# A change to a kernel

A Trainium2 kernel in raw Bass. Each change is traced through the code before it is run; then its result is given, and at the end why.

## The reference

~~~python
import numpy as np
import jax
import jax.numpy as jnp
def _softmax(x, axis=-1):
    return jax.nn.softmax(x, axis=axis)
def _gelu(x):
    return jax.nn.gelu(x, approximate=True)
def _silu(x):
    return jax.nn.silu(x)
def _sigmoid(x):
    return jax.nn.sigmoid(x)
def _layernorm(x, axis=-1, eps=1e-5):
    m = jnp.mean(x, axis=axis, keepdims=True)
    v = jnp.var(x, axis=axis, keepdims=True)
    return (x - m) / jnp.sqrt(v + eps)
def _scatter_add(tgt, idx, src, axis=0):
    return tgt.at[idx].add(src)
def _segment_sum(src, seg, n):
    return jax.ops.segment_sum(src, seg, n)
kernel_name = 'mk_conv_preact_d2_conv_nchw32_ba6612'
def setup_inputs(seed: int = 0):
    np.random.seed(seed)
    _w = jnp.asarray
    def _rec_inputs():
        import jax
        import jax.numpy as jnp
        _gk = jax.random.key(seed)
        x = -0.0001546 + 1 * jax.random.normal(jax.random.fold_in(_gk, 1), (8, 32, 512, 512), jnp.float32)
        return x
    x = _rec_inputs()
    def _L0_conv_setup():
        import jax, jax.numpy as jnp
        import numpy as np
        from jax import lax
        S_X = 0.05
        S_W = 0.01
        S_OUT = 0.1
        QMIN, QMAX = (-128.0, 127.0)
        N, C_IN, H, W = (16, 32, 512, 512)
        C_OUT, KH, KW = (32, 3, 3)
        def _quantize(v, scale):
            return jnp.clip(jnp.round(v / scale), QMIN, QMAX)
        key = jax.random.key(seed)
        kx, kw, kb = jax.random.split(key, 3)
        x = jax.random.normal(kx, (N, C_IN, H, W), dtype=jnp.float32)
        weight = jax.random.normal(kw, (C_OUT, C_IN, KH, KW), dtype=jnp.float32) * 0.02
        bias = jax.random.normal(kb, (C_OUT,), dtype=jnp.float32) * 0.1
        return {'x': x, 'weight': weight, 'bias': bias}
    _L0_conv_all = _L0_conv_setup()
    _L0_conv_in = {k: v for k, v in _L0_conv_all.items() if k in ('weight', 'bias', )}
    del _L0_conv_all
    def _L1_conv_setup():
        import jax, jax.numpy as jnp
        import numpy as np
        K = 5
        def _adaptive_pool_matrix(size: int, k: int) -> jnp.ndarray:
            P = np.zeros((k, size), np.float32)
            for i in range(k):
                s = i * size // k
                e = -(-(i + 1) * size // k)
                P[i, s:e] = 1.0 / (e - s)
            return jnp.asarray(P)
        key = jax.random.key(seed)
        k1, k2, k3 = jax.random.split(key, 3)
        B, Cin, Cout, H, W = (8, 32, 32, 256, 256)
        x = jax.random.normal(k1, (B, Cin, H, W), jnp.float32)
        conv_w = jax.random.normal(k2, (Cout, Cin), jnp.float32) * (1.0 / np.sqrt(Cin))
        conv_b = jax.random.normal(k3, (Cout,), jnp.float32) * 0.01
        return {'x': x, 'conv_w': conv_w, 'conv_b': conv_b}
    _L1_conv_all = _L1_conv_setup()
    _L1_conv_in = {k: v for k, v in _L1_conv_all.items() if k in ('conv_w', 'conv_b', )}
    del _L1_conv_all
    return {
        "x": x,
        "L0_conv_weight": _L0_conv_in["weight"],
        "L0_conv_bias": _L0_conv_in["bias"],
        "L1_conv_conv_w": _L1_conv_in["conv_w"],
        "L1_conv_conv_b": _L1_conv_in["conv_b"],
    }
def reference(x, L0_conv_weight, L0_conv_bias, L1_conv_conv_w, L1_conv_conv_b):
    import jax
    import jax.numpy as jnp
    def _L0_conv_ref(x, weight, bias):
        import jax, jax.numpy as jnp
        import numpy as np
        from jax import lax
        S_X = 0.05
        S_W = 0.01
        S_OUT = 0.1
        QMIN, QMAX = (-128.0, 127.0)
        N, C_IN, H, W = (16, 32, 512, 512)
        C_OUT, KH, KW = (32, 3, 3)
        def _quantize(v, scale):
            return jnp.clip(jnp.round(v / scale), QMIN, QMAX)
        x_q = _quantize(x, S_X)
        w_q = _quantize(weight, S_W)
        acc = lax.conv_general_dilated(x_q, w_q, window_strides=(1, 1), padding=((1, 1), (1, 1)), rhs_dilation=(1, 1), dimension_numbers=('NCHW', 'OIHW', 'NCHW'))
        out_fp = acc * (S_X * S_W) + bias[None, :, None, None]
        out_q = jnp.clip(jnp.round(out_fp / S_OUT), QMIN, QMAX)
        return out_q * S_OUT
    def _L1_conv_ref(x, conv_w, conv_b):
        import jax, jax.numpy as jnp
        import numpy as np
        K = 5
        def _adaptive_pool_matrix(size: int, k: int) -> jnp.ndarray:
            P = np.zeros((k, size), np.float32)
            for i in range(k):
                s = i * size // k
                e = -(-(i + 1) * size // k)
                P[i, s:e] = 1.0 / (e - s)
            return jnp.asarray(P)
        B, Cin, H, W = x.shape
        feat = jnp.einsum('bihw,oi->bohw', x, conv_w) + conv_b[None, :, None, None]
        C = feat.shape[1]
        Ph = _adaptive_pool_matrix(H, K)
        Pw = _adaptive_pool_matrix(W, K)
        filt = jnp.einsum('kh,bchw,lw->bckl', Ph, feat, Pw)
        pad = (K - 1) // 2
        if (K - 1) % 2 == 0:
            p = ((pad, pad), (pad, pad))
        else:
            p = ((pad + 1, pad), (pad + 1, pad))
        inp = feat.reshape(1, B * C, H, W)
        w = filt.reshape(B * C, 1, K, K)
        out = jax.lax.conv_general_dilated(inp, w, window_strides=(1, 1), padding=p, dimension_numbers=('NCHW', 'OIHW', 'NCHW'), feature_group_count=B * C)
        return out.reshape(B, C, H, W)
    def _gn(v, G=16, eps=1e-5):
        B_, C_, H_, W_ = v.shape
        g = v.reshape(B_, G, C_ // G, H_, W_)
        m = jnp.mean(g, axis=(2, 3, 4), keepdims=True)
        s = jnp.var(g, axis=(2, 3, 4), keepdims=True)
        return ((g - m) / jnp.sqrt(s + eps)).reshape(v.shape)
    def _ln_c(v, eps=1e-6):
        m = jnp.mean(v, axis=1, keepdims=True)
        s = jnp.var(v, axis=1, keepdims=True)
        return (v - m) / jnp.sqrt(s + eps)
    def _ln_t(v, eps=1e-5):
        m = jnp.mean(v, axis=-1, keepdims=True)
        s = jnp.var(v, axis=-1, keepdims=True)
        return (v - m) / jnp.sqrt(s + eps)
    def _to_tokens(v):
        B_, C_, H_, W_ = v.shape
        return v.reshape(B_, C_, H_ * W_).transpose(0, 2, 1)
    def _from_tokens(t, like):
        B_, C_, H_, W_ = like.shape
        return t.transpose(0, 2, 1).reshape(B_, C_, H_, W_)
    x = x + _L0_conv_ref(_gn(x), L0_conv_weight, L0_conv_bias)
    x = x + _L1_conv_ref(_gn(x), L1_conv_conv_w, L1_conv_conv_b)
    return x
_drawn_inputs = setup_inputs
def setup_inputs(seed=0):
    import zlib
    import numpy as np
    out = dict(_drawn_inputs(seed))
    spreads = {}
    factors = {}
    for name, (base, spread) in spreads.items():
        noise = np.random.default_rng([zlib.crc32(name.encode()), seed]).standard_normal(out[name].shape)
        drawn = base * np.exp(spread * noise) if base else spread * noise
        out[name] = jnp.asarray(drawn.astype(out[name].dtype))
    for name, factor in factors.items():
        out[name] = (out[name] * factor).astype(out[name].dtype)
    return out
~~~

## The kernel

This version passes the check below. Parts that the changes do not touch are left out, as marked.

~~~python
from contextlib import ExitStack
import concourse.bass as bass
from concourse import mybir
ALU = mybir.AluOpType
ACT = mybir.ActivationFunctionType
AX = mybir.AxisListType
F32 = mybir.dt.float32
F16 = mybir.dt.float16
BF16 = mybir.dt.bfloat16
I8 = mybir.dt.int8
P = 128
C = 32
H = W = 512
Q = P // C
GROUP = 2
NBINS = 5
S_X, S_W, S_OUT = 0.05, 0.01, 0.1
EPS = 1e-5
JB = 8
B_CHUNKS = H // 4 // JB
X_SLOTS = 8
# ... lines 22 to 25 left out
ROWS_IN, ROWS_OUT = 64, 60
BLOCKS = -(-H // ROWS_OUT)
HW2 = W // 2
FP = HW2 + 2
STEPS = 8
XR_SLOTS = 3
FS = 64.0
def edges(i):
    return i * H // NBINS, -(-(i + 1) * H // NBINS)
SHARED = [edges(i + 1)[0] for i in range(NBINS - 1)]
# ... lines 36 to 60 left out
def weights_and_masks(nc, ctx, k, w0, b0, w1, b1):
    def tmp(name, shape, dt):
        return ctx.enter_context(nc.sbuf_tensor(name, shape, dt))
# ... lines 64 to 69 left out
    chain = ctx.enter_context(nc.semaphore("weights_chain"))
    n_loads = 0
    with nc.Block() as block:
# ... lines 73 to 82 left out
        def _(pool):
# ... lines 84 to 86 left out
            for q in range(Q):
# ... lines 88 to 96 left out
                pool.affine_select(out=m, in_=m, compare_op=ALU.not_equal, fill=1.0, base=-C * q,
                                   pattern=[[0, Q], [-1, C]], channel_multiplier=1).then_inc(pool_chain, 1)
                n += 1
        @block.scalar
        def _(act):
            act.wait_ge(loaded, 16 * (4 * Q + 1))
            act.activation(w0q[:, :, :], w0f[:, :, :], ACT.Identity, scale=1.0 / S_W).then_inc(quantised, 1)
            act.activation(k.q_bias[:, :], k.b0col[:, :], ACT.Identity, scale=1.0 / S_OUT).then_inc(quantised, 1)
# ... lines 105 to 141 left out
class Counted:
    def __init__(self, nc, ctx):
        self.nc, self.ctx, self.made = nc, ctx, []
    def __call__(self, name):
        s = self.ctx.enter_context(self.nc.semaphore(name))
        self.made.append(s)
        return s
    def start(self, eng):
        for s in self.made:
            eng.sem_inc(s, 1)
def wait(eng, semaphore, n):
    eng.wait_ge(semaphore, n + 1)
class GroupStatistics:
    LINKS = 9
    def __init__(self, nc, ctx, k, sem, name, width, ps):
        def tmp(n):
            return ctx.enter_context(nc.sbuf_tensor(f"{name}_{n}", [P, width], F32))
        self.k, self.ps, self.width = k, ps, width
        self.own_mean, self.mean, self.spread, self.root, self.half, self.rstd = (
            tmp(n) for n in ("own_mean", "mean", "spread", "root", "half", "rstd"))
        self.chain, self.given, self.product_done, self.var_ready, self.root_done = (
            sem(f"{name}_{n}") for n in ("chain", "given", "product_done", "var_ready", "root_done"))
    def link(self, dve, t, n, ins):
        ins.then_inc(self.chain, 1)
        wait(dve, self.chain, t * self.LINKS + n)
    def vector_means(self, dve, t, own):
        dve.tensor_copy(self.own_mean[:, :], own[:, :, 0]).then_inc(self.given, 1)
    def vector_spread(self, dve, t, own):
        wait(dve, self.product_done, t * 2 + 1)
# ... lines 171 to 173 left out
        dve.tensor_tensor(self.spread[:, :], self.spread[:, :], own[:, :, 1], ALU.add).then_inc(self.given, 1)
    def vector_variance(self, dve, t):
        wait(dve, self.product_done, t * 2 + 2)
        dve.tensor_scalar(self.spread[:, :], self.ps[:, 1, 0:self.width], EPS, None, ALU.add).then_inc(self.var_ready, 1)
    def vector_rstd(self, dve, t):
        wait(dve, self.root_done, t + 1)
# ... lines 180 to 184 left out
    def tensor(self, pe, t):
        for i, rhs in enumerate((self.own_mean, self.spread)):
            wait(pe, self.given, t * 2 + i + 1)
            pe.matmul(self.ps[:, i, 0:self.width], self.k.same_group[:, :], rhs[:, :], start=True, stop=True).then_inc(self.product_done, 1)
    def scalar(self, act, t):
        wait(act, self.var_ready, t + 1)
        act.activation(self.root[:, :], self.spread[:, :], ACT.Sqrt).then_inc(self.root_done, 1)
def quantised_conv(nc, nb, k, x, x1, own, sums):
    with ExitStack() as ctx:
        def sb(name, shape, dt):
            return ctx.enter_context(nc.sbuf_tensor(name, shape, dt))
        sem = Counted(nc, ctx)
        N = B_CHUNKS
        xt = sb("b_x", [P, X_SLOTS, JB, W], F32)
# ... lines 199 to 212 left out
        ps = ctx.enter_context(nc.psum_tensor("b_ps", [P, 3, 2, 512], F32))
        ps_g = ctx.enter_context(nc.psum_tensor("b_ps_g", [P, 2, 512], F32))
        x_loaded = [sem(f"b_x_loaded{s}") for s in range(X_SLOTS)]
        x1_stored = [ctx.enter_context(nc.semaphore(f"b_x1_stored{s}")) for s in range(X_SLOTS)]
        starter = sb("b_starter", [P, X_SLOTS], F32)
        stream_loaded = [sem(f"b_stream_loaded{s}") for s in range(2)]
        stream_read = [sem(f"b_stream_read{s}") for s in range(2)]
        first_read = sem("b_first_read")
        rounded = sem("b_rounded")
        cast = sem("b_cast")
        conv_done = sem("b_conv_done")
        out_rounded = sem("b_out_rounded")
        added = sem("b_added")
        scales = sem("b_scales")
        padded = sem("b_padded")
        measured = sem("b_measured")
        chain = sem("b_chain")
        all_taken = sem("b_all_taken")
        aggregated = sem("b_aggregated")
        gs = GroupStatistics(nc, ctx, k, sem, "b_gs", 1, ps_g)
# ... lines 233 to 235 left out
        def wait_stored(eng, s, n):
            eng.wait_ge(x1_stored[s], n + 16)
        xv = x.rearrange("b c (n j r) w -> b n r c j w", j=JB, r=4)
        next_x = x[1:nb, :, :, :].rearrange("b c (n j r) w -> b n r c j w", j=JB, r=4)
        x1v = x1.rearrange("b c (n j r) w -> b n r c j w", j=JB, r=4)
        def loads_at(b, n):
            return (b + 1) * (2 * LOAD) + (0 if n < AHEAD else LOAD if n < AHEAD + X_SLOTS else 2 * LOAD)
        def load_chunk(sp, xv, b, n):
            s = n % X_SLOTS
            for r in range(Q):
                sp.dma_start(xt[C * r:C * r + C, s, :, :], xv[b, n, r, :, :, :]).then_inc(x_loaded[s], 16)
# ... lines 247 to 251 left out
        def _(sp):
            sem.start(sp)
            wait(sp, padded, 1)
            for i, n in enumerate([*range(AHEAD, N), *range(AHEAD)]):
                if i >= X_SLOTS:
                    wait(sp, first_read, i - X_SLOTS + 1)
                load_chunk(sp, xv, 0, n)
            def body(b, more):
                for n in range(N + 1):
                    m = n + X_SLOTS - 3
                    if AHEAD <= m < N:
                        wait_stored(sp, m % X_SLOTS, b * (2 * LOAD) + (LOAD if m >= X_SLOTS else 0))
                        load_chunk(sp, xv, b, m)
                    elif more and N <= m < N + AHEAD:
                        wait_stored(sp, m % X_SLOTS, b * (2 * LOAD) + 2 * LOAD)
                        load_chunk(sp, next_x, b, m - N)
                    if more and n < STREAMED:
                        for h in range(2):
                            wait(sp, stream_read[h], b * STREAMED + n)
# ... lines 271 to 273 left out
            wait(sp, first_read, N - AHEAD)
# ... lines 275 to 278 left out
        def _(act):
            wait(act, padded, 1)
            def round_x(b, n):
                if n == 0:
                    wait(act, scales, b + 1)
                wait(act, x_loaded[n % X_SLOTS], loads_at(b, n))
                wait(act, cast, b * N + n)
                act.activation(x8[:, :, :], xt[:, n % X_SLOTS, :, :], ACT.Identity, bias=shift[:, :],
                               scale=scale[:, :]).then_inc(rounded, 1)
            def widen_x(b, n):
                wait(act, rounded, b * N + n + 1)
                wait(act, conv_done, b * (G * N) + max(0, G * (n - XQ_SLOTS + 1) + 1))
                act.activation(xq[:, n % XQ_SLOTS, :, 1:W + 1], x8[:, :, :], ACT.Identity).then_inc(cast, 1)
            def round_out(b, n, i):
                g = G * n + i
                wait(act, conv_done, b * (G * N) + g + 1)
                if i % 2 == 0:
                    wait(act, added, b * (2 * N) + max(0, g // 2 - 1))
                act.activation(q8[:, i // 2, 2 * (i % 2):2 * (i % 2) + 2, :], ps[:, g % 3, :, :], ACT.Identity,
                               bias=k.q_bias[:, :], scale=S_X * S_W / S_OUT).then_inc(out_rounded, 1)
# ... lines 299 to 317 left out
        def _(pe):
            def body(b, more):
                for n in range(N):
                    for i in range(G):
                        g = G * n + i
                        wait(pe, out_rounded, b * (G * N) + max(0, g - 2))
                        if i == 0:
                            wait(pe, cast, b * N + n + 1)
                        if i == G - 1 and n < N - 1:
                            wait(pe, cast, b * N + n + 2)
                        for j in range(2):
# ... lines 329 to 341 left out
                            last = inner(2, False, True)
                        last.then_inc(conv_done, 1)
# ... lines 344 to 350 left out
        def _(dve):
            for s in range(XQ_SLOTS):
                dve.memset(xq[:, s, :, 0:1], 0.0)
                last = dve.memset(xq[:, s, :, W + 1:W + 2], 0.0)
            last.then_inc(padded, 1)
            TAIL = 2 + 2 * NSEG + 1
            def take(tile, n, j0, rows):
                for j in range(rows):
                    last = dve.bn_stats(st_x[:, n * JB + j0 + j, :], tile[:, j, :])
                return last
            def means(t):
                dve.bn_aggr(mv_x[:, 0, :], st_x[:, :, :]).then_inc(aggregated, 1)
                wait(dve, aggregated, t + 1)
                gs.vector_means(dve, t, mv_x)
            def new_scales(t):
                gs.vector_rstd(dve, t)
                gs.link(dve, t, 9, dve.tensor_scalar(scale[:, :], gs.rstd[:, :], 1.0 / S_X, None, ALU.mult))
                dve.scalar_tensor_tensor(shift[:, :], gs.mean[:, :], -1.0, scale[:, :], ALU.mult, ALU.mult).then_inc(scales, 1)
            def body(b, more):
                tail = [0]
                def link(ins):
                    tail[0] += 1
                    ins.then_inc(chain, 1)
                    wait(dve, chain, b * TAIL + tail[0])
                for n in range(N):
                    s = n % X_SLOTS
                    for m in TAKEN[n] if more else ():
                        if m < RESIDENT:
                            wait(dve, x_loaded[m], loads_at(b + 1, m))
                            last = take(xt[:, m, :, :], m, 0, JB)
                        else:
                            for h in range(2):
                                wait(dve, stream_loaded[h], b * (STREAMED * LOAD) + (m - RESIDENT + 1) * LOAD)
                                take(xs[:, h, :, :], m, JB // 2 * h, JB // 2).then_inc(stream_read[h], 1)
                    if more and n == N - 2:
                        last.then_inc(all_taken, 1)
                        wait(dve, all_taken, b + 1)
                        dve.memset(gate[:, :], 0.0)
                        means(b + 1)
                    for h in range(2):
                        g = 2 * n + h
                        wait(dve, out_rounded, b * (G * N) + 2 * g + 2)
                        rows = xt[:, s, 4 * h:4 * h + 4, :]
                        dve.scalar_tensor_tensor(rows, q8[:, h, :, :], S_OUT, rows, ALU.mult, ALU.add).then_inc(added, 1)
# ... lines 395 to 398 left out
                    wait(dve, added, b * (2 * N) + 2 * n + 2)
# ... lines 400 to 405 left out
                    for i in range(0, NBINS - 1, 2):
                        lo, step = SHARED[i], SHARED[i + 1] - SHARED[i]
                        last = dve.tensor_copy(cols[:, i:i + 2, n * JB:(n + 1) * JB],
                                               xt[:, s, :, lo:lo + step + 1:step].rearrange("p j i -> p i j"))
                    last.then_inc(measured, 1)
                    if more and n == N - 2:
                        gs.vector_variance(dve, b + 1)
                wait(dve, measured, b * N + N)
# ... lines 414 to 425 left out
            for i, n in enumerate([*range(AHEAD, N), *range(AHEAD)]):
                wait(dve, x_loaded[n % X_SLOTS], LOAD * (i // X_SLOTS + 1))
                last = take(xt[:, n % X_SLOTS, :, :], n, 0, JB).then_inc(first_read, 1)
            wait(dve, first_read, N)
# ... lines 430 to 437 left out
        def _(pool):
            def body(b):
                for n in range(N):
                    s = n % X_SLOTS
                    wait(pool, measured, b * N + n + 1)
                    for r in range(Q):
                        pool.dma_start(x1v[b, n, r, :, :, :], xt[C * r:C * r + C, s, :, :]).then_inc(x1_stored[s], 16)
# ... lines 445 to 450 left out
def statistics_of_x1(nc, nb, k, own, mean, rstd):
    with ExitStack() as ctx:
        sem = Counted(nc, ctx)
        ps = ctx.enter_context(nc.psum_tensor("s_ps", [P, 2, 512], F32))
        gs = GroupStatistics(nc, ctx, k, sem, "s_gs", nb, ps)
        kept = sem("s_kept")
        block = ctx.enter_context(nc.Block())
        @block.sync
        def _(sp):
            sem.start(sp)
# ... lines 461 to 467 left out
        def _(dve):
# ... lines 469 to 474 left out
            wait(dve, kept, 1)
def filters(nc, nb, k, sums, mean, rstd, table_d, bias_d):
    lots = -(-nb // 4)
    with ExitStack() as ctx:
        def sb(name, shape, dt=F32):
            return ctx.enter_context(nc.sbuf_tensor(name, shape, dt))
        def sem(name):
            return ctx.enter_context(nc.semaphore(name))
# ... lines 483 to 490 left out
        bsplit = sb("f_bsplit", [1, nb, 2, 16, C], F16)
        ps = ctx.enter_context(nc.psum_tensor("f_ps", [P, 3, 512], F32))
        chain, bins_ready, products, scaled, tables_ready, stored = (
            sem(n) for n in ("f_chain", "f_bins_ready", "f_products", "f_scaled", "f_tables_ready", "f_stored"))
        block = ctx.enter_context(nc.Block())
        @block.tensor
        def _(pe):
# ... lines 498 to 501 left out
            for b in range(nb):
                col, lot = C * (b % 4), b // 4
                pe.matmul(ps[col:col + C, 1, 32 * lot:32 * lot + 25], k.w1t[0:C, :], pooled[0:C, b, :], start=True, stop=True)
            for b in range(nb):
                last = pe.matmul(ps[0:1, 2, C * b:C * b + C], mr[0:C, b:b + 1], k.w1t[0:C, :], start=True, stop=True)
            last.then_inc(products, 1)
        @block.vector
        def _(dve):
# ... lines 510 to 515 left out
            for i in range(NBINS):
                link(dve.tensor_copy(rows[:, :, i, :], sums[:, :, 2 * i, :]))
                if i < NBINS - 1:
                    link(dve.scalar_tensor_tensor(rows[:, :, i, :], sums[:, :, 2 * i + 1, :], k.below[:, i:i + 1],
                                                  rows[:, :, i, :], ALU.mult, ALU.add))
                if i > 0:
                    link(dve.scalar_tensor_tensor(rows[:, :, i, :], sums[:, :, 2 * i - 1, :], k.above[:, i - 1:i],
                                                  rows[:, :, i, :], ALU.mult, ALU.add))
            link(dve.tensor_copy(bins[:, :, :, :], rows[:, :, :, 0:NBINS]))
            link(dve.tensor_tensor(bins[:, :, :, 0:NBINS - 1], bins[:, :, :, 0:NBINS - 1], rows[:, :, :, NBINS:], ALU.add))
            dve.tensor_tensor(bins[:, :, :, 1:NBINS], bins[:, :, :, 1:NBINS], rows[:, :, :, NBINS:], ALU.add).then_inc(bins_ready, 1)
            dve.wait_ge(products, 1)
            for b in range(nb):
                link(dve.tensor_tensor(pooled[:, b, :], ps[:, 0, 25 * b:25 * b + 25],
                                       k.bin_weight[:, :, :].rearrange("p i l -> p (i l)"), ALU.mult))
                link(dve.tensor_scalar(pooled[:, b, :], pooled[:, b, :], mean[:, b:b + 1], rstd[:, b:b + 1],
                                       ALU.subtract, ALU.mult))
            dve.tensor_tensor(mr[:, :], mean[:, :], rstd[:, :], ALU.mult).then_inc(scaled, 1)
            dve.wait_ge(products, 2)
            for lot in range(lots):
                n = min(4, nb - 4 * lot) * C
                link(dve.tensor_scalar(fl[0:n, lot, :], ps[0:n, 1, 32 * lot:32 * lot + 25], FS, k.b1col[0:n, :], ALU.mult, ALU.add))
                link(dve.tensor_copy(split[0:n, lot, 0, :], fl[0:n, lot, :]))
                link(dve.tensor_tensor(split[0:n, lot, 1, :], fl[0:n, lot, :], split[0:n, lot, 0, :], ALU.subtract))
                v = split[0:n, lot, :, :].rearrange("p t (k l) -> p t k l", k=NBINS)
                for u in range(NBINS):
                    for p_in in range(2):
                        for p_out in range(2):
                            ds = [d for d in range(3) if 0 <= 2 * (d - 1) + p_in - p_out + 2 < NBINS]
                            l0 = 2 * (ds[0] - 1) + p_in - p_out + 2
                            last = dve.tensor_copy(table[0:n, lot, p_in, :, ds[0]:ds[-1] + 1, p_out, ROWS_IN - NBINS + 1 + u],
                                                   v[:, :, NBINS - 1 - u, l0:l0 + 2 * len(ds) - 1:2])
                link(last)
            for b in range(nb):
                link(dve.tensor_tensor(brow[0:1, b, :], k.b1row[0:1, :], ps[0:1, 2, C * b:C * b + C], ALU.subtract))
            link(dve.tensor_copy(bsplit[0:1, :, 0, 0, :], brow[0:1, :, :]))
            link(dve.tensor_tensor(bsplit[0:1, :, 1, 0, :], brow[0:1, :, :], bsplit[0:1, :, 0, 0, :], ALU.subtract))
            n = 1
            while n < 16:
                for t in range(2):
                    link(dve.tensor_copy(bsplit[0:1, :, t, n:2 * n, :], bsplit[0:1, :, t, 0:n, :]))
                n *= 2
            dve.nop().then_inc(tables_ready, 1)
        @block.sync
        def _(sp):
            sp.wait_ge(tables_ready, 1)
            for lot in range(lots):
                n = min(4, nb - 4 * lot)
                for a in range(2):
                    sp.dma_start(table_d[4 * lot:4 * lot + n, a, :, :, :].rearrange("b o t m -> b o (t m)"),
                                 table[0:n * C, lot, a, :, :, :, :].rearrange("p t d e m -> p (t d e m)")).then_inc(stored, 16)
            sp.dma_start(bias_d.rearrange("(a b) t n -> a (b t n)", a=1),
                         bsplit[0:1, :, :, :, :].rearrange("p b t r o -> p (b t r o)")).then_inc(stored, 16)
            sp.wait_ge(stored, 16 * (2 * lots + 1))
def depthwise(nc, nb, k, x1, rstd, table_d, bias_d, out):
# ... lines 571 to 592 stand in the diff
        N = BLOCKS
        TILES = N * STEPS
        assert TILES % XR_SLOTS == 0
        last_rows = H - ROWS_OUT * (N - 1)
        def valid(i):
            return (2 if i == 0 else 0), min(ROWS_IN, H + 2 - ROWS_OUT * i)
# ... lines 599 to 775 stand in the diff
    table_d = nc.dram_tensor("table_scratch", [nb, 2, C, 2, P * 6], F16).ap()
    bias_d = nc.dram_tensor("bias_scratch", [nb, 2, 512], F16).ap()
    with ExitStack() as ctx:
        def sb(name, shape, dt):
            return ctx.enter_context(nc.sbuf_tensor(name, shape, dt))
        k = Consts()
        k.same_group = sb("same_group", [P, P], F32)
        k.same_channel = sb("same_channel", [P, P], F32)
        k.w0main = sb("w0main", [P, 3, Q, C], BF16)
        k.w0edge = sb("w0edge", [P, 3, C], BF16)
        k.w1t = sb("w1t", [P, C], F32)
        k.wf = sb("w1_diag", [P, Q, C], F32)
        k.wh = sb("w1_high", [P, Q, C], F16)
        k.wl = sb("w1_low", [P, Q, C], F16)
        k.b0col = sb("b0col", [P, 1], F32)
        k.q_bias = sb("q_bias", [P, 1], F32)
        k.b1col = sb("b1col", [P, 1], F32)
        k.b1row = sb("b1row", [1, C], F32)
        k.below = sb("below", [P, NBINS - 1], F32)
        k.above = sb("above", [P, NBINS - 1], F32)
        k.bin_weight = sb("bin_weight", [P, NBINS, NBINS], F32)
        k.inside = sb("inside", [P, 3, 2, ROWS_IN], F16)
        own = sb("own", [P, nb, 2], F32)
        mean = sb("mean", [P, nb], F32)
        rstd = sb("rstd", [P, nb], F32)
        with ExitStack() as tmp:
            weights_and_masks(nc, tmp, k, w0, b0, w1, b1)
        with nc.sbuf_tensor("sums", [P, nb, NSEG, 2 * NBINS - 1], F32) as sums:
            quantised_conv(nc, nb, k, x, x1, own, sums)
            statistics_of_x1(nc, nb, k, own, mean, rstd)
            filters(nc, nb, k, sums, mean, rstd, table_d, bias_d)
        depthwise(nc, nb, k, x1, rstd, table_d, bias_d, out)
_INS = ["x", "L0_conv_weight", "L0_conv_bias", "L1_conv_conv_w", "L1_conv_conv_b"]
_OUTS = [((8, 32, 512, 512), "float32")]
def kernel(**inputs):
    import numpy as _np
    import concourse.bacc as _bacc
    from concourse import mybir as _mybir
    from concourse.bass_utils import run_bass_kernel_spmd as _run
    nc = _bacc.Bacc("TRN2", target_bir_lowering=False, num_devices=1)
    arrays, args = {}, []
    for name in _INS:
        a = _np.ascontiguousarray(inputs[name])
        arrays[f"in_{name}_dram"] = a
        args.append(nc.dram_tensor(f"in_{name}_dram", a.shape, _mybir.dt.from_np(a.dtype), kind="ExternalInput").ap())
    for i, (shape, dtype) in enumerate(_OUTS):
        dt = _mybir.dt.from_np(_np.dtype(dtype))
        args.append(nc.dram_tensor(f"out_{i}_dram", shape, dt, kind="ExternalOutput").ap())
    conv_preact_2(nc, *args)
    r = _run(nc, [arrays], core_ids=[0])
    got = tuple(r.results[0][f"out_{i}_dram"] for i in range(len(_OUTS)))
    return got[0]
~~~

## The check

Each version is built for the chip and then run in the instruction-level simulator with its race detector on. The run must end, and the outputs must be finite and agree with the reference within bounds. A version can fail by a data race, a semaphore race, a deadlock, NaN or inf, wrong values, a read of memory that it has not written, or a refusal by the build. The simulator fills memory that was never written with NaN and refuses most reads of bytes that still belong to an earlier tile. The race detector takes semaphore waits and drains, with what follows from them, as order. Queue order serves between TensorE's matmuls and transposes, except in the row-tile case below; on another engine it does not order a compute instruction's write after an earlier compute instruction's read, whatever the distance. It also counts as data races, when nothing orders them, two engines on one PSUM bank and 32-partition quadrant, reads included; two matmuls from different row tiles of one tiling mode into one bank and quadrant; and two Pool instructions in which different Q7 cores both read or both write the same 16 partitions, the cores being counted from each operand's start partition. A wait on an engine's compute instruction covers its earlier compute instructions. Most reads of SBUF or PSUM bytes last written under another tensor's name are refused, padding included.

## Change 1, to the kernel above

~~~diff
--- before.py
+++ after.py
@@ -571,22 +571,24 @@
     with ExitStack() as ctx:
         def sb(name, shape, dt):
             return ctx.enter_context(nc.sbuf_tensor(name, shape, dt))
-        def sem(name):
-            return ctx.enter_context(nc.semaphore(name))
+        sem = Counted(nc, ctx)
         xt = sb("c_x", [P, ROWS_IN, P], F32)
         z = sb("c_z", [P, 2, 2, 2, ROWS_IN, ROWS_IN // 2], F16)
         feat = sb("c_feat", [P, 2, 2, C, FP], F16)
         tt = sb("c_tt", [P, C, 2, 3, 2 * ROWS_IN], F16)
         xr = sb("c_xr", [P, XR_SLOTS, 4, W], F32)
-        bias = sb("c_bias", [P, 512], F16)
+        bias = sb("c_bias", [P, 2, 512], F16)
         rs = sb("c_rs", [P, 1], F32)
         cps = ctx.enter_context(nc.psum_tensor("c_cps", [P, 2, 8, P], F32))
         tps = ctx.enter_context(nc.psum_tensor("c_tps", [P, 2, 4, HW2], F32))
         x1_loaded, bias_loaded = sem("c_x1_loaded"), sem("c_bias_loaded")
         t_loaded = [sem(f"c_t_loaded{i}") for i in range(4)]
         xr_loaded = [sem(f"c_xr_loaded{i}") for i in range(XR_SLOTS)]
-        stored = [sem(f"c_stored{i}") for i in range(XR_SLOTS)]
-        zero_rows, cleared, rs_ready = sem("c_zero_rows"), sem("c_cleared"), sem("c_rs_ready")
+        stored = [ctx.enter_context(nc.semaphore(f"c_stored{i}")) for i in range(XR_SLOTS)]
+        starter = sb("c_starter", [P, XR_SLOTS], F32)
+        def wait_stored(eng, s, n):
+            eng.wait_ge(stored[s], n + 16)
+        zero_rows, cleared = sem("c_zero_rows"), sem("c_cleared")
         zh_done, zl_done = sem("c_zh_done"), sem("c_zl_done")
         conv_done, fh_done, fl_done = sem("c_conv_done"), sem("c_fh_done"), sem("c_fl_done")
         band_done, summed = sem("c_band_done"), sem("c_summed")
@@ -599,177 +601,210 @@
         def rows_out(i):
             return min(ROWS_OUT, H - ROWS_OUT * i)
         x1v = x1.rearrange("b c h (q w) -> b q c h w", q=Q)
+        assert nb % 2 == 0
+        PAIRS = nb // 2
+        def count(p, e, each, n):
+            return p * (2 * each) + (e * each + n)
+        def own(j):
+            return j // N, j % N
+        def another(p, e):
+            return not (isinstance(p, int) and p == PAIRS - 1 and e == 1)
+        def run(eng, group):
+            group(0, 0, 0, True, False)
+            if PAIRS > 1:
+                with eng.Fori(0, PAIRS - 1) as p:
+                    for e in range(2):
+                        for j in range(1, N + 1):
+                            group(p, e, j, True, True)
+            for e in range(2):
+                for j in range(1, N + 1):
+                    group(PAIRS - 1, e, j, e == 0 or j < N, True)
         block = ctx.enter_context(nc.Block())
         @block.sync
         def _(sp):
-            def load_x1(b, i):
-                sp.wait_ge(zh_done, b * (4 * N) + 4 * i)
-                sp.wait_ge(zl_done, b * (4 * N) + 4 * i)
+            def load_x1(p, e, j):
+                if (e, j) != (0, 0):
+                    wait(sp, zl_done, count(p, e, 4 * N, 4 * j))
+                de, i = own(j)
                 lo, hi = valid(i)
                 r0 = ROWS_OUT * i - 2
                 for q in range(Q):
-                    sp.dma_start(xt[C * q:C * q + C, lo:hi, :], x1v[b, q, :, r0 + lo:r0 + hi, :]).then_inc(x1_loaded, 16)
-            def load_xr(b, i, s):
+                    sp.dma_start(xt[C * q:C * q + C, lo:hi, :], x1v[e + de::2][p, q, :, r0 + lo:r0 + hi, :]).then_inc(x1_loaded, 16)
+            def load_xr(p, e, i, s):
                 m = STEPS * i + s
-                sp.wait_ge(stored[m % XR_SLOTS], b * (TILES // XR_SLOTS * 16) + (m // XR_SLOTS) * 16)
+                wait_stored(sp, m % XR_SLOTS, count(p, e, TILES // XR_SLOTS * 16, m // XR_SLOTS * 16))
                 n, r0 = rows_out(i), ROWS_OUT * i
                 sp.dma_start(xr[0:n, m % XR_SLOTS, :, :],
-                             x1[b, 4 * s:4 * s + 4, r0:r0 + n, :].rearrange("c h w -> h c w")).then_inc(xr_loaded[m % XR_SLOTS], 16)
-            sp.wait_ge(cleared, 1)
-            with sp.Fori(0, nb) as b:
-                load_x1(b, 0)
-                sp.wait_ge(conv_done, b * TILES)
-                sp.dma_start(bias[0:2, :], bias_d[b, :, :]).then_inc(bias_loaded, 16)
-                sp.wait_ge(band_done, b * TILES)
-                for g in range(4):
-                    for p_in in range(2):
-                        src = table_d[b, p_in, 8 * g:8 * g + 8, :, :].rearrange("o t (f m) -> (o t f) m", m=P)[:, 1:ROWS_IN + 1]
-                        src = bass.AP(tensor=src.tensor, offset=src.offset, ap=[[1, ROWS_IN]] + [list(v) for v in src.ap][-2:])
-                        dst = tt[ROWS_IN * p_in:ROWS_IN * p_in + ROWS_IN, 8 * g:8 * g + 8, :, :, :]
-                        sp.dma_start(dst.rearrange("k o t d (e h) -> k (o t d e) h", e=2), src).then_inc(t_loaded[g], 16)
-                for i in range(N + 1):
-                    for s in range(STEPS):
-                        if i >= 1:
-                            load_xr(b, i - 1, s)
-                        if i + 1 < N and s == 2:
-                            load_x1(b, i + 1)
+                             x1[e::2][p, 4 * s:4 * s + 4, r0:r0 + n, :].rearrange("c h w -> h c w")).then_inc(xr_loaded[m % XR_SLOTS], 16)
+            def load_bias(p, e):
+                sp.dma_start(bias[0:2, e % 2, :], bias_d[e::2][p, :, :]).then_inc(bias_loaded, 16)
+            def load_table(p, e, g):
+                for p_in in range(2):
+                    src = table_d[e::2][p, p_in, 8 * g:8 * g + 8, :, :].rearrange("o t (f m) -> (o t f) m", m=P)[:, 1:ROWS_IN + 1]
+                    src = bass.AP(tensor=src.tensor, offset=src.offset, ap=[[1, ROWS_IN]] + [list(v) for v in src.ap][-2:])
+                    dst = tt[ROWS_IN * p_in:ROWS_IN * p_in + ROWS_IN, 8 * g:8 * g + 8, :, :, :]
+                    sp.dma_start(dst.rearrange("k o t d (e h) -> k (o t d e) h", e=2), src).then_inc(t_loaded[g], 16)
+            def group(p, e, j, pointwise, banded):
+                if not banded:
+                    load_x1(p, e, 0)
+                    load_bias(p, 0)
+                    for g in range(4):
+                        load_table(p, e, g)
+                for s in range(STEPS):
+                    if banded:
+                        load_xr(p, e, j - 1, s)
+                    if pointwise and j == N and s in (5, 7):
+                        wait(sp, band_done, count(p, e, TILES, TILES - STEPS + s - 3))
+                        load_table(p, e + 1, (s - 5) // 2)
+                    if pointwise and j == N and s == 7:
+                        for g in (2, 3):
+                            wait(sp, band_done, count(p, e, TILES, TILES - STEPS + 2 * g + 2))
+                            load_table(p, e + 1, g)
+                    if s == 2 and pointwise and (j < N - 1 or another(p, e)):
+                        load_x1(p, e, j + 1)
+                    if s == 2 and pointwise and j == N - 1 and another(p, e):
+                        load_bias(p, e + 1)
+            sem.start(sp)
+            wait(sp, cleared, 1)
+            run(sp, group)
         @block.gpsimd
         def _(pool):
-            pool.memset(bias[:, :], 0.0)
+            for m in range(XR_SLOTS):
+                pool.dma_start(starter[0:1, m:m + 1], x1[0, 0, 0:1, 0:1]).then_inc(stored[m], 16)
+            pool.memset(bias[:, :, :], 0.0)
             pool.memset(feat[:, :, :, :, 0:1].rearrange("p a b c d -> p (a b c) d"), 0.0)
             pool.memset(feat[:, :, :, :, FP - 1:FP].rearrange("p a b c d -> p (a b c) d"), 0.0).then_inc(cleared, 1)
-            def store(b, i, s):
-                m = STEPS * i + s
-                n, r0 = rows_out(i), ROWS_OUT * i
-                pool.wait_ge(summed, b * TILES + m + 1)
-                pool.dma_start(out[b, 4 * s:4 * s + 4, r0:r0 + n, :].rearrange("c h w -> h c w"),
-                               xr[0:n, m % XR_SLOTS, :, :]).then_inc(stored[m % XR_SLOTS], 16)
-            with pool.Fori(0, nb) as b:
-                for i in range(N):
-                    for s in range(STEPS):
-                        store(b, i, s)
+            wait(pool, cleared, 1)
+            def group(p, e, j, pointwise, banded):
+                if not banded:
+                    return
+                for s in range(STEPS):
+                    m = STEPS * (j - 1) + s
+                    n, r0 = rows_out(j - 1), ROWS_OUT * (j - 1)
+                    wait(pool, summed, count(p, e, TILES, m + 1))
+                    pool.dma_start(out[e::2][p, 4 * s:4 * s + 4, r0:r0 + n, :].rearrange("c h w -> h c w"),
+                                   xr[0:n, m % XR_SLOTS, :, :]).then_inc(stored[m % XR_SLOTS], 16)
+            run(pool, group)
             for m in range(XR_SLOTS):
-                pool.wait_ge(stored[m], nb * (TILES // XR_SLOTS) * 16)
+                wait_stored(pool, m, nb * (TILES // XR_SLOTS) * 16)
         def taken(part):
             return slice(64 * (part // 2) + part % 2, 64 * (part // 2) + 64, 2)
-        def ready(eng, b, i):
-            eng.wait_ge(x1_loaded, b * (N * Q * 16) + (i + 1) * (Q * 16))
-            if i in (0, N - 1):
-                eng.wait_ge(zero_rows, b * 2 + (1 if i == 0 else 2))
-        def convert_order(i, s):
-            out = []
-            if 1 <= i < N and s < 2:
-                out.append((i, 2 + s))
-            if i + 1 < N and s >= STEPS - 2:
-                out.append((i + 1, s - (STEPS - 2)))
-            return out
+        def convert_order(p, e, j, s):
+            if 1 <= j and s < 2:
+                return [(j, 2 + s)]
+            if s >= STEPS - 2 and (j + 1 < N or another(p, e)):
+                return [(j + 1, s - (STEPS - 2))]
+            return []
         @block.scalar
         def _(act):
-            def high(b, i, part):
-                ready(act, b, i)
-                if i == 0:
-                    act.wait_ge(conv_done, b * TILES)
-                else:
-                    act.wait_ge(conv_done, b * TILES + STEPS * (i - 1) + 4 * (part // 2 + 1))
+            def high(p, e, j, part):
+                wait(act, x1_loaded, count(p, e, N * Q * 16, (j + 1) * (Q * 16)))
+                if j in (0, N - 1, N) and part % 2 == 0:
+                    wait(act, zero_rows, count(p, e, 2, 2 if j == N - 1 else 3 if j == N else 1))
+                if (e, j) != (0, 0):
+                    wait(act, conv_done, count(p, e, TILES, STEPS * (j - 1) + 4 * (part // 2 + 1)))
                 act.activation(z[:, 0, part // 2, part % 2, :, :], xt[:, ::-1, taken(part)], ACT.Identity,
                                scale=rs[:, :]).then_inc(zh_done, 1)
-            act.wait_ge(cleared, 1)
-            with act.Fori(0, nb) as b:
-                act.wait_ge(rs_ready, b + 1)
-                for part in range(4):
-                    high(b, 0, part)
-                for i in range(N):
-                    act.wait_ge(band_done, b * TILES + max(0, STEPS * (i - 1)))
-                    for s in range(STEPS):
-                        for blk, part in convert_order(i, s):
-                            high(b, blk, part)
-                        act.wait_ge(conv_done, b * TILES + STEPS * i + s + 1)
-                        dst = feat[:, i % 2, 0, :, 1:FP - 1].rearrange("p o (q j) -> p o q j", q=Q)[:, :, :, 8 * s:8 * s + 8]
-                        act.activation(dst, cps[:, s % 2, :, :].rearrange("p j (q o) -> p o q j", q=Q), ACT.Identity).then_inc(fh_done, 1)
+            def group(p, e, j, pointwise, banded):
+                if not pointwise:
+                    return
+                if not banded:
+                    for part in range(4):
+                        high(p, e, 0, part)
+                else:
+                    wait(act, band_done, count(p, e, TILES, STEPS * (j - 1)))
+                for s in range(STEPS):
+                    for blk, part in convert_order(p, e, j, s):
+                        high(p, e, blk, part)
+                    wait(act, conv_done, count(p, e, TILES, STEPS * j + s + 1))
+                    dst = feat[:, (e * N + j) % 2, 0, :, 1:FP - 1].rearrange("p o (q j) -> p o q j", q=Q)[:, :, :, 8 * s:8 * s + 8]
+                    act.activation(dst, cps[:, s % 2, :, :].rearrange("p j (q o) -> p o q j", q=Q), ACT.Identity).then_inc(fh_done, 1)
+            wait(act, cleared, 1)
+            run(act, group)
         @block.vector
         def _(dve):
-            def low(b, i, part):
-                dve.wait_ge(zh_done, b * (4 * N) + 4 * i + part + 1)
+            def low(p, e, j, part):
+                wait(dve, zh_done, count(p, e, 4 * N, 4 * j + part + 1))
                 dve.scalar_tensor_tensor(z[:, 1, part // 2, part % 2, :, :], xt[:, ::-1, taken(part)], rs[:, :],
                                          z[:, 0, part // 2, part % 2, :, :], ALU.mult, ALU.subtract).then_inc(zl_done, 1)
-            dve.wait_ge(cleared, 1)
-            with dve.Fori(0, nb) as b:
-                dve.wait_ge(zh_done, b * (4 * N))
-                dve.wait_ge(zl_done, b * (4 * N))
-                dve.tensor_copy(rs[:, :], rstd[:, bass.ds(b, 1)]).then_inc(rs_ready, 1)
-                dve.memset(xt[:, 0:2, :], 0.0).then_inc(zero_rows, 1)
-                dve.wait_ge(rs_ready, b + 1)
-                dve.wait_ge(zero_rows, b * 2 + 1)
-                for part in range(4):
-                    low(b, 0, part)
-                for i in range(N + 1):
-                    for s in range(STEPS):
-                        if i == N - 2 and s == 3:
-                            dve.wait_ge(zl_done, b * (4 * N) + 4 * (N - 1))
-                            dve.memset(xt[:, valid(N - 1)[1]:, :], 0.0).then_inc(zero_rows, 1)
-                        for blk, part in convert_order(i, s):
-                            if blk == N - 1 and part == 0:
-                                dve.wait_ge(zero_rows, b * 2 + 2)
-                            low(b, blk, part)
-                        if i < N:
-                            dve.wait_ge(fh_done, b * TILES + STEPS * i + s + 1)
-                            hi, lo = (feat[:, i % 2, t, :, 1:FP - 1].rearrange("p o (q j) -> p o q j", q=Q)[:, :, :, 8 * s:8 * s + 8]
-                                      for t in range(2))
-                            dve.tensor_tensor(lo, cps[:, s % 2, :, :].rearrange("p j (q o) -> p o q j", q=Q), hi,
-                                              ALU.subtract).then_inc(fl_done, 1)
-                        if i >= 1:
-                            m = STEPS * (i - 1) + s
-                            n = rows_out(i - 1)
-                            dve.wait_ge(band_done, b * TILES + m + 1)
-                            dve.wait_ge(xr_loaded[m % XR_SLOTS], b * (TILES // XR_SLOTS * 16) + (m // XR_SLOTS + 1) * 16)
-                            for p in range(2):
-                                res = xr[0:n, m % XR_SLOTS, :, :].rearrange("h c (j p) -> h p c j", p=2)[:, p, :, :]
-                                last = dve.scalar_tensor_tensor(res, tps[ROWS_IN * p:ROWS_IN * p + n, s % 2, :, :], 1.0 / FS,
-                                                                res, ALU.mult, ALU.add)
-                            last.then_inc(summed, 1)
+            def group(p, e, j, pointwise, banded):
+                if not banded:
+                    dve.tensor_copy(rs[:, :], rstd[:, 0:1])
+                    dve.memset(xt[:, 0:2, :], 0.0).then_inc(zero_rows, 1)
+                    for part in range(4):
+                        low(p, e, 0, part)
+                for s in range(STEPS):
+                    if pointwise and s == 3 and j == N - 2:
+                        wait(dve, zl_done, count(p, e, 4 * N, 4 * (N - 1)))
+                        dve.memset(xt[:, valid(N - 1)[1]:, :], 0.0).then_inc(zero_rows, 1)
+                    if pointwise and s == 3 and j == N - 1 and another(p, e):
+                        wait(dve, zl_done, count(p, e, 4 * N, 4 * N))
+                        dve.memset(xt[:, 0:2, :], 0.0)
+                        dve.tensor_copy(rs[:, :], rstd[:, e + 1::2][:, bass.ds(p, 1)]).then_inc(zero_rows, 1)
+                    for blk, part in convert_order(p, e, j, s) if pointwise else ():
+                        low(p, e, blk, part)
+                    if pointwise:
+                        wait(dve, fh_done, count(p, e, TILES, STEPS * j + s + 1))
+                        hi, lo = (feat[:, (e * N + j) % 2, t, :, 1:FP - 1].rearrange("p o (q j) -> p o q j", q=Q)[:, :, :, 8 * s:8 * s + 8]
+                                  for t in range(2))
+                        dve.tensor_tensor(lo, cps[:, s % 2, :, :].rearrange("p j (q o) -> p o q j", q=Q), hi,
+                                          ALU.subtract).then_inc(fl_done, 1)
+                    if banded:
+                        m = STEPS * (j - 1) + s
+                        n = rows_out(j - 1)
+                        wait(dve, band_done, count(p, e, TILES, m + 1))
+                        wait(dve, xr_loaded[m % XR_SLOTS], count(p, e, TILES // XR_SLOTS * 16, (m // XR_SLOTS + 1) * 16))
+                        for h in range(2):
+                            res = xr[0:n, m % XR_SLOTS, :, :].rearrange("h c (j p) -> h p c j", p=2)[:, h, :, :]
+                            last = dve.scalar_tensor_tensor(res, tps[ROWS_IN * h:ROWS_IN * h + n, s % 2, :, :], 1.0 / FS,
+                                                            res, ALU.mult, ALU.add)
+                        last.then_inc(summed, 1)
+            wait(dve, cleared, 1)
+            run(dve, group)
         @block.tensor
         def _(pe):
             wh = k.wh[:, :, :].rearrange("p q o -> p (q o)")
             wl = k.wl[:, :, :].rearrange("p q o -> p (q o)")
-            def pointwise(b, i, s):
+            def pointwise(p, e, j, s):
                 if s % 4 == 0:
-                    pe.wait_ge(zl_done, b * (4 * N) + 4 * i + 2 * (s // 4 + 1))
+                    wait(pe, zl_done, count(p, e, 4 * N, 4 * j + 2 * (s // 4 + 1)))
+                de, i = own(j)
                 if i == 0 and s == 0:
-                    pe.wait_ge(bias_loaded, b * 16 + 16)
-                pe.wait_ge(fl_done, b * TILES + max(0, STEPS * i + s - 1))
+                    wait(pe, bias_loaded, count(p, e, 16, de * 16 + 16))
+                wait(pe, fl_done, count(p, e, TILES, max(0, STEPS * j + s - 1)))
                 m = 1 if i == 0 else 2 if i == N - 1 else 0
                 inside = k.inside[:, m, :, :].rearrange("p a h -> p (a h)")
                 flat = cps[:, s % 2, :, :].rearrange("p j n -> p (j n)")
                 for h in range(2):
-                    pe.matmul(flat[:, 512 * h:512 * h + 512], inside, bias[:, :], start=True, stop=False)
-                    for j in range(4 * h, 4 * h + 4):
-                        zh, zl = (z[:, t, s // 4, :, :, 8 * (s % 4) + j].rearrange("p a h -> p (a h)") for t in range(2))
-                        dst = cps[:, s % 2, j, :]
+                    pe.matmul(flat[:, 512 * h:512 * h + 512], inside, bias[:, (e + de) % 2, :], start=True, stop=False)
+                    for c in range(4 * h, 4 * h + 4):
+                        zh, zl = (z[:, t, s // 4, :, :, 8 * (s % 4) + c].rearrange("p a h -> p (a h)") for t in range(2))
+                        dst = cps[:, s % 2, c, :]
                         pe.matmul(dst, zh, wh, start=False, stop=False)
                         pe.matmul(dst, zh, wl, start=False, stop=False)
-                        last = pe.matmul(dst, zl, wh, start=False, stop=(j % 4 == 3))
+                        last = pe.matmul(dst, zl, wh, start=False, stop=(c % 4 == 3))
                 last.then_inc(conv_done, 1)
-            def banded(b, i, s):
+            def banded(p, e, i, s):
                 if s == 0:
-                    pe.wait_ge(fl_done, b * TILES + STEPS * (i + 1))
+                    wait(pe, fl_done, count(p, e, TILES, STEPS * (i + 1)))
                 if i == 0 and s % 2 == 0:
-                    pe.wait_ge(t_loaded[s // 2], b * 32 + 32)
-                pe.wait_ge(summed, b * TILES + max(0, STEPS * i + s - 1))
+                    wait(pe, t_loaded[s // 2], count(p, e, 32, 32))
+                wait(pe, summed, count(p, e, TILES, max(0, STEPS * i + s - 1)))
                 for o in range(4 * s, 4 * s + 4):
                     n = 0
                     for d in range(3):
                         for tp, fp in ((0, 0), (0, 1), (1, 0)):
-                            last = pe.matmul(tps[:, s % 2, o % 4, :], tt[:, o, tp, d, :], feat[:, i % 2, fp, o, d:d + HW2],
+                            last = pe.matmul(tps[:, s % 2, o % 4, :], tt[:, o, tp, d, :], feat[:, (e * N + i) % 2, fp, o, d:d + HW2],
                                              start=(n == 0), stop=(n == 8))
                             n += 1
                 last.then_inc(band_done, 1)
-            with pe.Fori(0, nb) as b:
-                for i in range(N + 1):
-                    for s in range(STEPS):
-                        if i < N:
-                            pointwise(b, i, s)
-                        if i >= 1:
-                            banded(b, i - 1, s)
+            def group(p, e, j, do_pointwise, do_banded):
+                for s in range(STEPS):
+                    if do_pointwise:
+                        pointwise(p, e, j, s)
+                    if do_banded:
+                        banded(p, e, j - 1, s)
+            run(pe, group)
 def conv_preact_2(nc, x, w0, b0, w1, b1, out):
     nb = x.shape[0]
     x1 = nc.dram_tensor("x1_scratch", [nb, C, H, W], F32).ap()
~~~

### Trace

Step 1. Hunks in order.
- Hunk 1: `sem` becomes `Counted`; `bias` grows to `[P, 2, 512]`; `stored[0..2]` become plain semaphores with `wait_stored` (n+16); `starter` is added; `rs_ready` goes.
- Hunk 2, helpers: `count`, `own`, `another`, `run`: one group ahead, a `Fori` over pairs, a last pair unrolled.
- Hunk 2, sync: next-image loads of x1, bias and table are issued inside groups; touches `xt`, `bias`, `tt`, `xr`.
- Hunk 2, gpsimd: three starter DMAs, memsets, stores.
- Hunk 2, scalar and vector: `rs`, `xt` edge rows and `z` for the next image are made in groups N-1 and N; `feat` parity is `(e * N + j) % 2`.
- Hunk 2, tensor: `bias[:, (e + de) % 2, :]`, group loop.

Step 2. Constants: N = 9, TILES = 72, nb = 8, PAIRS = 4. SBUF bytes per partition: xt 32768, z 32768, feat 66048, tt 49152, xr 24576, bias 2048, rs 4, starter 12: 207376. Consts: same_group and same_channel 1024, w0main 768, w0edge 192, w1t 128, wf 512, wh and wl 512, three columns 12, b1row 128, below and above 32, bin_weight 100, inside 768, own 64, mean and rstd 64: 4304. The sum is 211680. The Trainium skill gives about 208 KiB usable, 212992. The roughly 1,200 bytes left take rounding of the small tensors to 32 or 64 bytes (under 500). PSUM stays 8 KiB + 8 KiB.

Step 3. Semaphore start. `sem.start(sp)` adds 1 to each counted semaphore before any sync load. Could a consumer count another increment as the start? `cleared` must reach 2, which needs both the start and Pool's memset. `cleared` is made before `zh_done`, so act and dve may leave that wait while sp is still adding. Act's first `high` waits `x1_loaded` 65, whose DMAs sp issues after all starts; dve's first `low` waits `zh_done`; PE waits `zl_done` 3. `zero_rows` is started before `cleared`. Each later count is downstream of the starts.

Step 4. `stored`: the starter gives 16; the first `load_xr` waits 16. A store follows `summed`, hence `xr_loaded`, hence that wait, so one increment set is in flight per slot. m = 3 waits 32, one store. The end value is 8·24·16 + 16, matching the last wait. The starter reads x1, stored three stages earlier, and its bytes are never read.

Step 5. Walk of `run`. Group(0,0,0); p = 0..2 with e 0,1, j 1..9; then p = 3. Group j = 9 does pointwise for block 0 of the next image, `own(9)` = (1,0), and banded for block 8. For e = 1, `x1v[2::2][p]` has 3 entries and p reaches 2. For p = 3, e = 1, j = 9 pointwise is False, and at j = 8 `another` is False, so no load of image 8. `rstd[:, 2::2]`, `bias_d[2::2]` and `table_d[2::2]` have the same bounds.

Step 6. `xt`. `load_x1(j+1)` at s = 2 waits `zl_done` 4(j+1): all lows of block j, which are issued by s = 1. Lows follow highs through `zh_done`, so both readers are finished. Block 8 loads rows 0..33; the memset of rows 34.. at j = 7, s = 3 waits `zl_done` 32, and is disjoint from the load in flight. At j = 8, s = 3 rows 0:2 are cleared after `zl_done` 36, while the block 9 load writes rows 2..63: disjoint again. Block 9's load overlaps the rows 34.. memset, but waits `zl_done` 36, after it on dve.

Step 7. `zero_rows` per image: 1 top, 2 bottom, 3 next top. `high` waits 1, 2 or 3 for j = 0, 8, 9; `count(p, e, 2, ...)` advances 2 per image, so next-top 3 is the next image's 1. Only even parts wait, but part 0 precedes part 1 on act. Is `rs` safe with `rs_ready` gone? The new value is written after `zl_done` 36, when highs and lows of block 8 have read the old one. The increment sits on the copy, or in group 0 on the memset after it, and a wait covers earlier instructions. Dve's own `low` reaches `rs` through `zh_done`, which act gave after `zero_rows`. That closes read-after-write on one engine.

Step 8. `z`: `high(j, part)` waits `conv_done` 8(j-1)+4(part//2+1), the last PE read of that half. For j = 9 part 0 that is 68; for j = 10 it is 76, the next image's block 0 half. `convert_order` gives (9,0),(9,1) at j = 8 and (9,2),(9,3),(10,0),(10,1) at j = 9; e+1, j = 1 continues with (1,2). 36 highs per image, equal to 4N.

Step 9. `feat` and PSUM. N is odd, so block 0 of image 1 uses parity 1: written with (0+9)%2, read with (9+0)%2. After e = 1, j = 9 parity is 0, matching the next pair. Act waits `band_done` 8(j-1), the end of block j-2; for j = 1 that is all of the previous image. PE tile t waits `fl_done` t-1, so `cps[t%2]`, two banks, has been read by both engines; dve's read waits `fh_done`. `tps` waits `summed` 8i+s-1 likewise.

Step 10. `bias`: at j = 8 `load_bias(e+1)` fills slot (e+1)%2, last read by the previous image. sp has just waited `zl_done` 36 of this image, downstream of `conv_done`, and PE finishes in order. PE waits 16·(image+1)+1. Rows 2.. are zeroed by Pool before `cleared`, in both slots.

Step 11. `tt`: table group g is read by banded steps 2g, 2g+1. s = 5 waits 64+2 before g = 0; s = 7 waits 68 for g = 1, then 70 and 72. Each is exactly the last read. PE waits `t_loaded` 32 per image, both DMAs.

Step 12. Deadlock at j = 9: sp stops at s = 7 on `band_done` 72. It has issued xr for m = 71, x1 block 10 at s = 2 and the bias. PE needs `summed` 70 (m = 69 loaded) and fl counts; act's high(10,0) at s = 6 needs `x1_loaded` 11·64 and `conv_done` 76; all are reachable. At s = 2 sp waits `zl_done` 40, from dve s = 0, 1, needing only m = 64 loaded. No cycle.

Step 13. Operand legality: stepped slices with a register index need an element offset of two images, an address expression like the old `b`; the builder's handling is not visible. Shapes match: bias [2,512], rs [P,1], starter [1,1]. `h` and `c` avoid shadowing `p` and `j`.

Step 14. No fault was found. The riskiest access is the early rewrite of `rs` and rows 0:2 at j = 8, closed by `wait(dve, zl_done, count(p, e, 4 * N, 4 * N))` and by act's `zero_rows` 3. The remaining doubt is the tight SBUF total and the stepped dynamic slices. The forecast is a pass.

Verdict before the run: it passes the check (chance of passing: 85 in 100).

### Result

The version passed the check.

## Why change 1 passed

A near version gave wrong values:

~~~text
output 0 (8, 32, 512, 512): relative error 1.287e-01 (under 2e-2 is asked for); farthest at (7, 13, 88, 421): 2.673959255218506 for -1.7740702629089355
~~~

From that version to this one:

~~~diff
--- before.py
+++ after.py
@@ -607,5 +607,5 @@
             return p * (2 * each) + (e * each + n)
         def own(j):
-            return (0, j) if j < N else (1, 0)
+            return j // N, j % N
         def another(p, e):
             return not (isinstance(p, int) and p == PAIRS - 1 and e == 1)
~~~

The place that broke in the near version is the image boundary inside one group. In group `j = 9` sync already calls `load_x1(p, e, j + 1)`, so `own` meets 10, although `pointwise` never passes more than 9. `return j // N, j % N` gives (1, 1) there: block 1 of the next image, `valid(1)` = (0, 64), `r0` = 58.

The near version's `return (0, j) if j < N else (1, 0)` agrees for 0 to 9 but gives (1, 0) for 10. It then loads block 0 a second time, into rows 2 to 63 of `xt`, while every later stage treats it as block 1. The DMA count per load stays `Q`, so all waits are still met and values stay finite. Image 0 escapes, because its block 1 is loaded at `j = 0`; images 1 to 7 get wrong filter output in rows 60 to 119. The message fits: wrong values only, farthest at image 7, row 88. Which other elements were off is not printed, but the two runs differ in this line alone. The rule comes from the code: an index map must be right over every value its callers pass.

On a chip. No chip run of this version is shown, and a pass in the simulator leaves that open.

The trace in hindsight. The forecast was right, but the deciding index was not closed. Step 5 evaluates `own(9)` = (1,0), and step 6 in its general form and step 12 by name ("x1 block 10", `zl_done` 40) follow the wait of that load without evaluating `own(10)` = (1, 1), the value on which the two versions differ. Recounted and holding: 211680 bytes of about 208 KiB, `zl_done` 36 and 40, `conv_done` 68 and 76, `band_done` 66, 68, 70, 72, the last `stored` wait of 3088. The pass settles step 2's allowance for rounding and step 13's doubt, which rested on unseen builder handling of stepped slices with a loop index.

To carry over. When a loop is software-pipelined across images, evaluate the index map for the furthest lookahead call, here `own(N + 1)`, and not only for the first value past the boundary; matching semaphore counts do not show that the right block was loaded.
